# A change to a kernel

A Trainium2 kernel in raw Bass. Each change is traced through the code before it is run; then its result is given, and at the end why.

## The inputs

From the reference program:

~~~python
kernel_name = 'mk_xattn_seq_d2_seqx_r4_e37ab4'
~~~

The reference program's inputs, by name, type and shape:

~~~text
x: float32 [32, 128, 512]
ctx_2048: float32 [32, 128, 512]
mask_Bx1xSxS2_ff0: float32 [32, 1, 128, 128]
L0_xattn_w_qk: float32 [128, 128]
L0_xattn_w_v: float32 [128, 128]
L0_xattn_b_v: float32 [128]
L0_xattn_w_t: float32 [128, 128]
L0_xattn_b_t: float32 [128]
L1_xattn_Wq: float32 [512, 512]
L1_xattn_bq: float32 [512]
L1_xattn_Wk: float32 [512, 128]
L1_xattn_bk: float32 [128]
L1_xattn_Wv: float32 [512, 128]
L1_xattn_bv: float32 [128]
L1_xattn_Wo: float32 [512, 512]
L1_xattn_bo: float32 [512]
L1_xattn_gamma: float32 [512]
L1_xattn_beta: float32 [512]
~~~

## The kernel

This version passes the check below. Parts that the changes do not touch are left out, as marked.

~~~python
from contextlib import ExitStack
import numpy as np
import concourse.bass as bass
from concourse import mybir
F32 = mybir.dt.float32
F32R = mybir.dt.float32r
I32 = mybir.dt.int32
ALU = mybir.AluOpType
ACT = mybir.ActivationFunctionType
AX = mybir.AxisListType
P = 128
B = 32
PAIRS = B // 2
N = 512
KC = N // P
# ... lines 16 to 20 left out
LN_EPS = 1e-6
ONE = P
A0 = P + 2
# ... lines 24 to 34 stand in the diff
LN_CONSTANTS = (1.0 / N, LN_EPS, 0.25, -0.5, 1.5)
C_ALL = C_LN + len(LN_CONSTANTS)
GEN_USES = ()
WIDE_USES = (
# ... lines 39 to 41 left out
def ring(uses, first, slots, stages, past):
    at, held = past
# ... lines 44 to 52 left out
def build_xattn(nc, x, ctx, mask, w_qk, w_v, w_t, b_t, Wq, Wk, Wv, Wo, bo, gamma, beta, columns, consts, out):
    es = ExitStack()
    with es:
        def sb(name, shape, dt=F32):
            return es.enter_context(nc.sbuf_tensor(name, shape, dt))
        def ps(name, shape):
            return es.enter_context(nc.psum_tensor(name, shape, F32))
# ... lines 60 to 72 stand in the diff
        gram_l = sb("gram_l", [P, P], F32R)
        cw_h = sb("cw_h", [P, CW], F32R)
        cw_l = sb("cw_l", [P, CW], F32R)
        cb_s = sb("cb_s", [P, X0])
        att = sb("att", [P, 2, KC, N])
        setup = att[:].rearrange("p a b n -> p (a b n)")
        cw_s = setup[:, 4 * N:4 * N + CW]
        wqk_s, wv_s, wt_s, wtT_s = (setup[:, 5 * N + n * P:5 * N + (n + 1) * P] for n in range(4))
        late = sb("late", [P, 2, 2, N])
# ... lines 82 to 86 left out
        wo_h = sb("wo_h", [P, G, N], F32R)
        wo_l = sb("wo_l", [P, G, N], F32R)
        bq_s = sb("bq_s", [P, G])
        bo_b = sb("bo_b", [P, N])
        gamma_b = sb("gamma_b", [P, N])
# ... lines 92 to 97 stand in the diff
        mk = sb("mk", [P, 2, P])
        xh = sb("xh", [P, 2, N], F32R)
        xl = sb("xl", [P, 2, N], F32R)
        yh = sb("yh", [P, 2, N], F32R)
        yl = sb("yl", [P, 2, N], F32R)
        zh = sb("zh", [P, 2, N], F32R)
        zl = sb("zl", [P, 2, N], F32R)
        ta = sb("ta", [P, 2, KC, CW])
# ... lines 106 to 134 left out
        at = sb("at", [P, N])
        ath = sb("ath", [P, G, P], F32R)
        atl = sb("atl", [P, G, P], F32R)
        bns = sb("bns", [P, 2, 6])
        mv = sb("mv", [P, 2, 2])
        nv = sb("nv", [P, 8, 2])
# ... lines 141 to 147 stand in the diff
            qh_done=4, xr_done=2, prob_done=16, side_done=4, ath_done=2, nrm_done=2,
            zl_done=2, negmax_done=8, rowinv_done=2, colneg_done=2, colinv_done=2, pre_done=8,
            x2_done=2, x2l_done=2, etl_done=2, kl_done=1, ql_done=4, max_done=16, mrow_done=3, mrep_done=1, dinv_done=2,
            at_done=2, atl_done=2, res_done=2, bns_done=2, ln_sums=1, ln_guess=1,
        )
        sem = {k: es.enter_context(nc.semaphore(k)) for k in SEMS}
        x_in = es.enter_context(nc.semaphore("x_in"))
        y_in = es.enter_context(nc.semaphore("y_in"))
        mask_in = es.enter_context(nc.semaphore("mask_in"))
        qstack_in = [es.enter_context(nc.semaphore(f"qstack_in{p}")) for p in range(KV // 2)]
        maxrow_in = [es.enter_context(nc.semaphore(f"maxrow_in{p}")) for p in range(KV // 2)]
        dens_in = es.enter_context(nc.semaphore("dens_in"))
        values_in = es.enter_context(nc.semaphore("values_in"))
        kstack_in = es.enter_context(nc.semaphore("kstack_in"))
# ... lines 162 to 175 stand in the diff
        wq_high = es.enter_context(nc.semaphore("wq_high"))
        wq_ready = es.enter_context(nc.semaphore("wq_ready"))
        wo_high = es.enter_context(nc.semaphore("wo_high"))
# ... lines 179 to 185 stand in the diff
        def wait(eng, name, pair, n):
            value = pair * SEMS[name] + (n + 1)
            if isinstance(value, int) and value <= 0:
                return
            eng.wait_ge(sem[name], value)
        RELEASE = {}
        for j in range(2):
            RELEASE[f"z{j}"] = ("zl_done", j, 0)
            RELEASE[f"et{j}"] = ("etl_done", j, 1)
            RELEASE[f"r{j}"] = ("xr_done", j, 2)
            RELEASE[f"wo{j}"] = ("res_done", j, 2)
            for k in range(4):
                RELEASE[f"tva{j}{k}"] = ("ta_raw", 4 * j + k, 1)
                RELEASE[f"en{j}{k}"] = ("exp_done", 4 * j + k, 1)
            for h in range(2):
                RELEASE[f"b{j}{h}"] = ("pre_done", 4 * j + 2 * h + 1, 1)
            for odd in range(2):
                RELEASE[f"o{j}{odd}"] = ("side_done", 2 * j + odd, 2)
            for kv in range(KV):
                RELEASE[f"st{j}{kv}"] = ("prob_done", 8 * j + kv, 2)
        for g in range(G):
            RELEASE[f"q{g}"] = ("ql_done", g, 2)
            for p in range(KV // 2):
# ... lines 209 to 214 stand in the diff
            gen, gen_past = ring(GEN_USES, 0, GEN_SLOTS, stages, past[0])
            wide, wide_past = ring(WIDE_USES, GEN_SLOTS, WIDE_SLOTS, stages, past[1])
            return {**gen, **wide}, (gen_past, wide_past)
        def slot(plan, name):
            return plan[name][0]
        def wait_slot(eng, plan, name, i, have=None):
            _, prev, back = plan[name]
            if prev is not None:
                signal, n, stage = RELEASE[prev]
                if have is not None and have[0] == signal:
# ... lines 225 to 231 stand in the diff
        assert [p[0] for p in full_past] == [p[0] for p in past]
        NEXT_TO_LAST, past = plans((1, 2), full_past)
        LAST, past = plans((2,), past)
        block = es.enter_context(nc.Block())
        @block.sync
        def _(sp):
            def load_x(pair):
                sp.dma_start(xs[:], x[bass.ts(pair, 2)].rearrange("b c n -> c b n")).then_inc(x_in, 16)
            def load_y(pair):
                sp.dma_start(ys[:], ctx[bass.ts(pair, 2)].rearrange("b c n -> c b n")).then_inc(y_in, 16)
            def load_mask(pair):
                sp.dma_start(mk[:], mask[bass.ts(pair, 2)].rearrange("b o l s -> l (b o) s")).then_inc(mask_in, 16)
            def store(pair, j):
                if j == 1 and isinstance(pair, int) and pair == PAIRS - 1:
                    sp.wait_ge(last_rows, 3)
                else:
                    wait(sp, "out_ready", pair, j)
                sp.dma_start(out[bass.ds(pair * 2 + j, 1)].rearrange("b l h -> l b h"),
                             outb[:, j:j + 1, :]).then_inc(out_sem[j], 16)
            def stack_q(q):
                wait(sp, "ql_done", q, G - 1)
                wait(sp, "st_ps", q - 1, 15)
                for p in range(KV // 2):
                    for part, src in enumerate((qh, ql, qh)):
                        sp.dma_start(qstack[32 * part:32 * part + 32, p].bitcast(F32),
                                     src[32 * p:32 * p + 32].bitcast(F32)).then_inc(qstack_in[p], 16)
            def stack_maxima(q):
                wait(sp, "mrep_done", q, 0)
                for p in range(KV // 2):
                    sp.dma_start(qstack[96:96 + MROWS, p].bitcast(F32),
                                 mrep[MROWS * p:MROWS * (p + 1)].bitcast(F32).unsqueeze(1).broadcast_to([MROWS, 2, G, P])
                                 ).then_inc(maxrow_in[p], 16)
            def gather_denominators(q, j):
                wait(sp, "side_done", q, 2 * j + 1)
                for odd in range(2):
                    sp.dma_start(dens[odd:P:2], sides[1 - odd:P:2, odd]).then_inc(dens_in, 16)
            def gather_values(q, j):
                sp.wait_ge(dens_in, (2 * q + j + 1) * 32)
                sp.dma_start(sides[1:P:2, 0], sides[1:P:2, 1]).then_inc(values_in, 16)
            def stack_k(i):
                wait(sp, "kb_done", i, 0)
                wait(sp, "kp_done", i, 0)
                wait(sp, "st_ps", i - 1, 15)
                for p in range(KV // 2):
                    rows, heads = slice(32 * p, 32 * p + 32), slice(2 * p, 2 * p + 2)
                    for part, src in enumerate((kph[rows], kph[rows], kpl[rows])):
                        sp.dma_start(kstack[32 * part:32 * part + 32, :, heads].bitcast(F32),
                                     src.bitcast(F32)).then_inc(kstack_in, 16)
            def load_late_weights():
                sp.dma_start(stage_w, Wq.rearrange("(k p) n -> p k n", p=P)).then_inc(wq_in, 16)
                for dst, src in ((bo_b, bo), (gamma_b, gamma), (beta_b, beta)):
# ... lines 283 to 288 stand in the diff
            def next_y(i):
                wait(sp, "y_split", i, 1)
                wait(sp, "et_ps", i, 1)
                load_y(i + 1)
            def next_mask(i):
                if not isinstance(i, int) or i > 0:
                    sp.wait_ge(mask_in, i * 16)
                wait(sp, "st_ps", i - 1, 15)
                load_mask(i)
            def iteration(i, load_next, s1, s2, s3, setup=False):
                if load_next:
                    next_x(i)
                if setup:
# ... lines 302 to 310 left out
                if s1:
                    next_mask(i)
# ... lines 313 to 329 stand in the diff
            sp.dma_start(all_masks, mask.rearrange("b o l s -> (b o l s)").rearrange("(p f) -> p f", p=P)
                         ).then_inc(allmask_in, 16)
            iteration(0, True, True, False, False, setup=True)
            iteration(1, True, True, True, False)
            iteration(2, True, True, True, True)
            with sp.Fori(3, PAIRS - 1) as i:
# ... lines 336 to 338 left out
            iteration(PAIRS + 1, False, False, False, True)
            for j in range(2):
# ... lines 341 to 348 stand in the diff
                wait(pool, "tva_ps", i - 1, 4 * j + 3)
                nc.gpsimd.tensor_tensor(xh[:, j], xs[:, j], one_col, ALU.mult).then_inc(sem["xh_done"], 1)
                wait(pool, "xh_done", i, j)
                nc.gpsimd.tensor_tensor(xl[:, j], xs[:, j], xh[:, j].bitcast(F32), ALU.subtract
                                        ).then_inc(sem["x_split"], 1)
            def split_y(i, j):
                if j == 0:
                    pool.wait_ge(y_in, i * 16 + 16)
                wait(pool, "en_ps", i - 1, 4 * j + 3)
                nc.gpsimd.tensor_tensor(yh[:, j], ys[:, j], one_col, ALU.mult).then_inc(sem["yh_done"], 1)
                wait(pool, "yh_done", i, j)
                nc.gpsimd.tensor_tensor(yl[:, j], ys[:, j], yh[:, j].bitcast(F32), ALU.subtract
                                        ).then_inc(sem["y_split"], 1)
            def spread_k(i):
# ... lines 363 to 366 left out
                nc.gpsimd.tensor_tensor(kph[:], kh[:].bitcast(F32).unsqueeze(2).broadcast_to(shape),
                                        parity.unsqueeze(1).unsqueeze(3).broadcast_to(shape), ALU.mult
                                        ).then_inc(sem["kb_done"], 1)
                nc.gpsimd.tensor_tensor(kpl[:], kl[:].bitcast(F32).unsqueeze(2).broadcast_to(shape),
                                        parity.unsqueeze(1).unsqueeze(3).broadcast_to(shape), ALU.mult
                                        ).then_inc(sem["kp_done"], 1)
            def add_bias(i, j, h):
                wait(pool, "ta_raw", i, 4 * j + 2 * h + 1)
                part = ta[:, j, 2 * h:2 * h + 2, 0:X0]
                nc.gpsimd.tensor_tensor(part, part, cb_s[:].unsqueeze(1).broadcast_to([P, 2, X0]), ALU.add
                                        ).then_inc(sem["ta_done"], 1)
            def scale_values(i, j):
                wait(pool, "rowinv_done", i, j)
                wait(pool, "ta_done", i, 2 * j + 1)
                part = ta[:, j, :, 0:BW]
                nc.gpsimd.tensor_tensor(part, part, rowinv[:, j].unsqueeze(2).broadcast_to([P, KC, BW]), ALU.mult
                                        ).then_inc(sem["tv_done"], 1)
            def residual_bias(q, j):
                wait(pool, "xr_done", q, j)
                nc.gpsimd.tensor_tensor(res[:, j], res[:, j], bo_b[:], ALU.add).then_inc(sem["xrb_done"], 1)
            def scale_shift(q, j):
                wait(pool, "nrm_done", q, j)
                nc.gpsimd.tensor_tensor(outb[:, j], outb[:, j], gamma_b[:], ALU.mult).then_inc(sem["gam_done"], 1)
                wait(pool, "gam_done", q, j)
                nc.gpsimd.tensor_tensor(outb[:, j], outb[:, j], beta_b[:], ALU.add).then_inc(sem["out_ready"], 1)
            def variance(q):
                step = [0]
                def link(ins):
                    ins.then_inc(sem["ln_var"], 1)
                    wait(pool, "ln_var", q, step[0])
# ... lines 397 to 402 left out
                link(op(dev, bns[:, :, 1], bns[:, :, 4], ALU.subtract))
                op(t, mv[:, :, 1], per_n, ALU.mult)
                link(op(dev, dev, dev, ALU.mult))
# ... lines 406 to 410 left out
            def newton_root(q):
                step = [0]
                def link(ins):
                    ins.then_inc(sem["ln_step"], 1)
                    wait(pool, "ln_step", q, step[0])
# ... lines 416 to 419 left out
                for old, new in ((yi[:].bitcast(F32), nv[:, 2]), (nv[:, 2], nv[:, 3]), (nv[:, 3], nv[:, 6])):
                    link(op(t, old, old, ALU.mult))
                    link(op(dev, t, half, ALU.mult))
                    link(op(t, dev, three_halves, ALU.add))
                    link(op(new, t, old, ALU.mult))
                link(op(shift, shift, nv[:, 6], ALU.mult))
            def x2_low(i, j):
                wait(pool, "x2h_done", i, j)
                wait(pool, "v_ps", i, 0)
                nc.gpsimd.tensor_tensor(x2l[:, :, j], x2[:, :, j], x2h[:, :, j].bitcast(F32), ALU.subtract).then_inc(sem["x2l_done"], 1)
            def at_low(q, j):
                wait(pool, "ath_done", q, j)
                wait(pool, "wo_ps", q, j - 1)
                nc.gpsimd.tensor_tensor(atl[:], at[:].rearrange("p (g l) -> p g l", g=G), ath[:].bitcast(F32), ALU.subtract
                   ).then_inc(sem["atl_done"], 1)
            def iteration(i, s1, s2, s3, split_next):
# ... lines 436 to 439 left out
                if split_next:
                    split_x(i + 1, 0)
# ... lines 442 to 447 left out
                if split_next:
                    split_x(i + 1, 1)
# ... lines 450 to 465 left out
                if split_next:
                    split_y(i + 1, 0)
                    split_y(i + 1, 1)
# ... lines 469 to 478 stand in the diff
            pool.wait_ge(rows_in, 16 * 3)
            iteration(1, True, True, False, True)
# ... lines 481 to 485 left out
            iteration(PAIRS + 1, False, False, True, False)
        @block.tensor
# ... lines 488 to 503 stand in the diff
                mm(o, gram_h[:], xl[:, j], start=False, stop=False)
# ... lines 505 to 510 stand in the diff
                mm(o[:, 0:CW], a, cw_h[:], start=True, stop=False)
                mm(o[:, 0:CW], b, cw_h[:], start=False, stop=False)
                mm(o[:, 0:X0], a, cw_l[:, 0:X0], start=False, stop=True).then_inc(sem["tva_ps"], 1)
            def energy(i, plan, j, n):
                name = f"en{j}{n}"
                if n == 0:
                    wait(pe, "zl_done", i, j)
                    wait(pe, "y_split", i, j)
                wait_slot(pe, plan, name, i)
                o = banks[:, slot(plan, name)]
                a, b = yh[:, j, bass.ts(n, P)], yl[:, j, bass.ts(n, P)]
                mm(o, a, zh[:, j], start=True, stop=False)
                mm(o, a, zl[:, j], start=False, stop=False)
                mm(o, b, zh[:, j], start=False, stop=True).then_inc(sem["en_ps"], 1)
            def attend(i, plan, j, h):
                name = f"b{j}{h}"
                if h == 0:
                    wait(pe, "tv_done", i, j)
                wait_slot(pe, plan, name, i)
                for half in range(2):
                    m = 2 * h + half
                    o = banks[:, slot(plan, name), half * 256:half * 256 + BW]
                    for n in range(KC):
                        last = mm(o, att[:, j, n, bass.ts(m, P)], ta[:, j, n, 0:BW], start=n == 0, stop=n == KC - 1)
                last.then_inc(sem["b_ps"], 1)
            def ctx_transpose(i, plan, j):
                name = f"et{j}"
                if j == 0:
                    pe.wait_ge(y_in, i * 16 + 16)
                wait_slot(pe, plan, name, i)
                for k in range(KC):
                    last = nc.tensor.transpose(banks[:, slot(plan, name), bass.ts(k, P)], ys[:, j, bass.ts(k, P)], ident)
                last.then_inc(sem["et_ps"], 1)
            def kv_project(i, plan, name, n, done):
                if isinstance(i, int) and i == 0:
# ... lines 546 to 548 left out
                o = banks[:, slot(plan, name), 0:2 * P]
                for k in range(KC):
                    mm(o, wkv_h[:, n, k], eth[:, k], start=k == 0, stop=False)
                    mm(o, wkv_h[:, n, k], etl[:, k], start=False, stop=False)
                    last = mm(o, wkv_l[:, n, k], eth[:, k], start=False, stop=k == KC - 1)
                last.then_inc(sem[done], 1)
            def v_transpose(i, plan):
                wait(pe, "vts_done", i, 0)
                wait_slot(pe, plan, "vt", i)
                for j in range(2):
                    last = nc.tensor.transpose(banks[:, slot(plan, "vt"), bass.ts(j, P)], vts[:, j], ident)
                last.then_inc(sem["vt_ps"], 1)
            def q_project(q, plan, i, g):
# ... lines 562 to 565 left out
                o = banks[:, slot(plan, name), 0:2 * P]
# ... lines 567 to 578 left out
            def max_scores(q, plan, i, g, masked):
                wait(pe, "ql_done", q, g)
                if g == 0:
                    wait(pe, "kb_done", q, 0)
# ... lines 583 to 598 left out
            def max_spread(q, plan, i):
                wait(pe, "mrow_done", q, 2)
                wait_slot(pe, plan, "m", i)
                mm(banks[:, slot(plan, "m")], mrow[:].rearrange("x p j t m -> x (p j t m)"),
                   ident_r[:].unsqueeze(1).broadcast_to([P, G, P]), start=True, stop=True).then_inc(sem["m_ps"], 1)
# ... lines 604 to 639 left out
            def iteration(i, plan, s0, s1, s2, masked):
# ... lines 641 to 704 left out
                    v_transpose(i, plan)
                    attend(i, plan, 1, 0)
                    attend(i, plan, 1, 1)
# ... lines 708 to 720 stand in the diff
            def rest(masked):
                if masked:
                    pe.wait_ge(mask_in, 16)
                iteration(1, SECOND, True, True, True, masked)
# ... lines 725 to 739 left out
        def _(act):
            ident_f, copy_f, exp_f = ACT.Identity, ACT.Copy, ACT.Exp
            def z_high(i, plan, j):
                wait(act, "z_ps", i + 1, j)
# ... lines 744 to 749 stand in the diff
                                     bias=negmax[:, j, n:n + 1], accum_out=rowsum[:, j, n:n + 1]
                                     ).then_inc(sem["exp_done"], 1)
            def tva_raw(i, plan, j, k):
# ... lines 753 to 755 left out
                nc.scalar.activation(ta[:, j, k], banks[:, slot(plan, f"tva{j}{k}"), 0:CW], copy_f
                                     ).then_inc(sem["ta_raw"], 1)
            def ctx_high(i, plan, j):
                wait(act, "et_ps", i, j)
                wait(act, "q_ps", i - 1, 3)
# ... lines 761 to 766 stand in the diff
                                     ident_f, bias=bk_s).then_inc(sem["kh_done"], 1)
            def v_biased(i, plan):
                wait(act, "v_ps", i, 0)
                wait(act, "vt_ps", i - 1, 0)
                nc.scalar.activation(vts[:], banks[:, slot(plan, "v"), 0:2 * P].rearrange("p (j s) -> p j s", j=2),
                                     ident_f, bias=bv_s).then_inc(sem["vts_done"], 1)
# ... lines 773 to 778 stand in the diff
                    nc.scalar.activation(dst[:, :, odd, odd:2 * HD:2], src[:, :, odd], copy_f
                                         ).then_inc(sem["v2_done"], 1)
            def x2_high(i, j):
                wait(act, "x2_done", i, j)
                wait(act, "v_ps", i, 0)
                nc.scalar.activation(x2h[:, :, j], x2[:, :, j], copy_f).then_inc(sem["x2h_done"], 1)
            def q_high(q, plan, g):
                wait(act, "q_ps", q, g)
                wait(act, "st_ps", q - 1, 15)
                nc.scalar.activation(qh[:, :, g], banks[:, slot(plan, f"q{g}"), 0:2 * P].rearrange("p (j l) -> p j l", j=2),
                                     ident_f, bias=bq_s[:, g:g + 1]).then_inc(sem["qh_done"], 1)
            def residual(q, plan, j):
                wait(act, "r_ps", q, j)
                wait(act, "nrm_done", q - 1, j)
                nc.scalar.activation(res[:, j], banks[:, slot(plan, f"r{j}")], copy_f).then_inc(sem["xr_done"], 1)
            def exp_scores(q, plan, j, kv):
                wait(act, "st_ps", q, 8 * j + kv)
                odd, p = kv // 4, kv % 4
                if p == 0:
                    wait(act, "o_ps", q, 2 * (j - 1) + odd)
                    if isinstance(q, int) and q == 0 and j == 0:
                        act.wait_ge(wo_ready, 1)
                nc.scalar.activation(prob[:, 2 * p + odd], banks[:, slot(plan, f"st{j}{kv}")], exp_f
                                     ).then_inc(sem["prob_done"], 1)
            def keep_sums(q, plan, j, odd):
                wait(act, "o_ps", q, 2 * j + odd)
                wait(act, "at_done", q, j - 1)
                nc.scalar.activation(sides[:, odd], banks[:, slot(plan, f"o{j}{odd}")], copy_f
                                     ).then_inc(sem["side_done"], 1)
            def at_high(q, j):
                wait(act, "at_done", q, j)
                wait(act, "wo_ps", q, j - 1)
                nc.scalar.activation(ath[:], at[:].rearrange("p (g l) -> p g l", g=G), copy_f
                                     ).then_inc(sem["ath_done"], 1)
            def normalise(q, j):
                wait(act, "ln_step", q, 12)
                store_before = q * 16
                if not isinstance(store_before, int) or store_before > 0:
# ... lines 817 to 824 left out
            def query_weights_high():
                act.wait_ge(wq_in, 16)
                nc.scalar.activation(wq_h[:].rearrange("p k g c -> p k (g c)"), stage_w, copy_f, scale=SCALE
                                     ).then_inc(wq_high, 1)
            def out_weights_high():
                act.wait_ge(wo_in, 16)
                nc.scalar.activation(wo_h[:], stage_o, copy_f).then_inc(wo_high, 1)
            def iteration(i, plan, s0, s1, s2, s3, setup=False):
# ... lines 833 to 867 left out
                if setup:
# ... lines 869 to 895 left out
                if setup:
                    query_weights_high()
                    sum_masks(1)
# ... lines 899 to 907 stand in the diff
            with act.Fori(3, PAIRS - 1) as i:
                iteration(i, FULL, True, True, True, True)
# ... lines 910 to 913 left out
        def _(dve):
            tt, stt, cp = nc.vector.tensor_tensor, nc.vector.scalar_tensor_tensor, nc.vector.tensor_copy
# ... lines 916 to 947 stand in the diff
                    wq_h[:].bitcast(F32).rearrange("p k g c -> p k (g c)"), ALU.mult, ALU.subtract
                    ).then_inc(wq_ready, 1)
            def setup_flag_marks():
# ... lines 951 to 958 stand in the diff
                tt(zl[:, j], banks[:, slot(plan, f"z{j}")], zh[:, j].bitcast(F32), ALU.subtract
                   ).then_inc(sem["zl_done"], 1)
            def energy_max(i, plan, j, n):
                wait(dve, "en_ps", i, 4 * j + n)
                wait(dve, "exp_done", i - 1, 4 * j + n)
                nc.vector.tensor_reduce(negmax[:, j, n:n + 1], banks[:, slot(plan, f"en{j}{n}")],
                                        AX.X, ALU.max, negate=True).then_inc(sem["negmax_done"], 1)
            def row_inverse(i, j):
                wait(dve, "exp_done", i, 4 * j + 3)
                wait(dve, "tv_done", i - 1, j)
                nc.vector.reciprocal(rowinv[:, j], rowsum[:, j]).then_inc(sem["rowinv_done"], 1)
            def layer0_out(i, plan, j):
                wait(dve, "b_ps", i, 2 * j + 1)
                first, second = slot(plan, f"b{j}0"), slot(plan, f"b{j}1")
                assert second == first + 1
                att_v = banks[:, first:first + 2].rearrange("p a (b c) -> p (a b) c", b=2)
                nc.vector.tensor_scalar(colneg[:, j], att_v[:, :, ONE], -1.0, -COL_EPS, ALU.mult, ALU.add
# ... lines 976 to 979 left out
                for m in range(KC):
                    stt(ta[:, j, m, A0:A0 + P], att_v[:, m, 0:P], colinv[:, j, m:m + 1], ta[:, j, m, A0:A0 + P],
                        ALU.mult, ALU.add).then_inc(sem["pre_done"], 1)
# ... lines 983 to 985 left out
                stt(x2[:, :, j], ta[:, j, :, A0:A0 + P], 0.0, ta[:, j, :, X0:CW], ALU.max, ALU.add
                    ).then_inc(sem["x2_done"], 1)
            def ctx_low(i, plan, j):
                wait(dve, "eth_done", i, j)
                wait(dve, "q_ps", i - 1, 3)
                tt(etl[:, :, j], banks[:, slot(plan, f"et{j}")].rearrange("p (k s) -> p k s", k=KC),
                   eth[:, :, j].bitcast(F32), ALU.subtract).then_inc(sem["etl_done"], 1)
            def k_low(i, plan):
                wait(dve, "kh_done", i, 0)
                wait(dve, "kp_done", i - 1, 0)
                stt(kl[:], banks[:, slot(plan, "k"), 0:2 * P].rearrange("p (j s) -> p j s", j=2), bk_s,
                    kh[:].bitcast(F32), ALU.add, ALU.subtract).then_inc(sem["kl_done"], 1)
            def q_low(q, plan, g):
                wait(dve, "qh_done", q, g)
                wait(dve, "st_ps", q - 1, 15)
                stt(ql[:, :, g], banks[:, slot(plan, f"q{g}"), 0:2 * P].rearrange("p (j l) -> p j l", j=2),
                    bq_s[:, g:g + 1], qh[:, :, g].bitcast(F32), ALU.add, ALU.subtract).then_inc(sem["ql_done"], 1)
            def score_max(q, plan, g, p):
# ... lines 1004 to 1006 left out
                nc.vector.tensor_reduce(maxima[:, 0, p, :, 2 * g:2 * g + 2],
                                        banks[:, slot(plan, f"mx{g}{p}")].rearrange("x (j o s) -> x j o s", j=2, o=2),
                                        AX.X, ALU.max, negate=True).then_inc(sem["max_done"], 1)
            def max_split(q):
# ... lines 1011 to 1015 left out
                red(high, heads.unsqueeze(3), AX.X, ALU.max).then_inc(sem["mrow_done"], 1)
                wait(dve, "mrow_done", q, 0)
                red(minus_high, high.bitcast(F32).unsqueeze(3), AX.X, ALU.max, negate=True).then_inc(sem["mrow_done"], 1)
                wait(dve, "mrow_done", q, 1)
                with nc.allow_low_precision(reason="two addends whose difference is rounded once, as the low part"):
                    red(low, maxima[:].rearrange("x t p j m -> x (p j) m t"), AX.X, ALU.add).then_inc(sem["mrow_done"], 1)
            def max_rows(q, plan):
                wait(dve, "m_ps", q, 0)
                wait(dve, "st_ps", q - 1, 15)
                tt(mrep[:], banks[:, slot(plan, "m")].rearrange("p (g l) -> p g l", g=G),
                   gmask.unsqueeze(2).broadcast_to([P, G, P]), ALU.mult).then_inc(sem["mrep_done"], 1)
# ... lines 1027 to 1029 left out
            def weigh_out(q, j):
# ... lines 1031 to 1033 left out
                tt(at[:], sides[:, 0], dens[:], ALU.mult).then_inc(sem["at_done"], 1)
            def residual_add(q, plan, j):
                wait(dve, "wo_ps", q, j)
                wait(dve, "xrb_done", q, j)
                tt(res[:, j], banks[:, slot(plan, f"wo{j}")], res[:, j], ALU.add).then_inc(sem["res_done"], 1)
            def row_statistics(q, j):
                wait(dve, "res_done", q, j)
                wait(dve, "ln_var", q - 1, 5)
                nc.vector.bn_stats(bns[:, j], res[:, j]).then_inc(sem["bns_done"], 1)
            def root_guess(q):
                wait(dve, "ln_var", q, 5)
                nc.vector.tensor_scalar(yi[:], nv[:, 0].bitcast(I32), -0.5, 1597463007.0, ALU.mult, ALU.add
                                        ).then_inc(sem["ln_guess"], 1)
            def finish_last_rows():
                q = PAIRS - 1
                wait(dve, "ln_step", q, 12)
                dve.wait_ge(out_sem[1], q * 16)
                nc.vector.tensor_scalar(outb[:, 1], res[:, 1], nv[:, 6, 1:2], nv[:, 7, 1:2], ALU.mult, ALU.add
                                        ).then_inc(last_rows, 1)
                dve.wait_ge(last_rows, 1)
                tt(outb[:, 1], outb[:, 1], gamma_b[:], ALU.mult).then_inc(last_rows, 1)
                dve.wait_ge(last_rows, 2)
                tt(outb[:, 1], outb[:, 1], beta_b[:], ALU.add).then_inc(last_rows, 1)
            def iteration(i, past, plan, s0, s1, s2, s3, setup=False):
                q = i - 1
                if s3:
                    residual_add(i - 2, past, 1)
                    row_statistics(i - 2, 1)
                if s2:
                    q_low(q, plan, 0)
                    q_low(q, plan, 1)
                if s1:
# ... lines 1066 to 1071 stand in the diff
                    q_low(q, plan, 2)
                if s1:
                    energy_max(i, plan, 0, 1)
# ... lines 1075 to 1106 left out
                    layer0_out(i, plan, 0)
                if s0:
                    z_low(i, plan, 0)
# ... lines 1110 to 1116 stand in the diff
                    inverse_denominators(q, 1)
# ... lines 1118 to 1127 stand in the diff
                iteration(i, FULL, FULL, True, True, True, True)
            iteration(PAIRS - 1, FULL, NEXT_TO_LAST, False, True, True, True)
            iteration(PAIRS, NEXT_TO_LAST, LAST, False, False, True, True)
            iteration(PAIRS + 1, LAST, None, False, False, False, True)
            finish_last_rows()
def shape_constants():
    c = np.zeros((P, C_ALL), np.float32)
    c[:, C_ID:C_ID + P] = np.eye(P)
# ... lines 1136 to 1142 stand in the diff
            c[pair * MROWS + row, C_GMASK + g] = 1.0
            c[3 * 32 + row, C_MODD + 2 * j + odd] = 1.0
    c[:, C_LN:C_ALL] = LN_CONSTANTS
    return c
def kernel(x, ctx_2048, mask_Bx1xSxS2_ff0, L0_xattn_w_qk, L0_xattn_w_v, L0_xattn_b_v, L0_xattn_w_t, L0_xattn_b_t,
# ... lines 1148 to 1151 left out
    wq = np.asarray(L1_xattn_Wq).reshape(N, KV, G, HD).transpose(0, 2, 1, 3).reshape(N, N)
    wo = np.asarray(L1_xattn_Wo).reshape(KV // 2, 2, G, HD, N).transpose(2, 0, 3, 1, 4).reshape(N, N)
    bq = np.asarray(L1_xattn_bq).reshape(KV, G, HD).transpose(0, 2, 1).reshape(P, G)
    columns = np.concatenate([bq] + [np.asarray(b).reshape(P, 1) for b in (L1_xattn_bk, L1_xattn_bv, L0_xattn_b_v)], 1)
    arrays = {
# ... lines 1157 to 1159 left out
        "in_columns": columns, "shape_constants": shape_constants(),
# ... lines 1161 to 1164 left out
    out = nc.dram_tensor("out_x", (B, P, N), F32, kind="ExternalOutput").ap()
# ... lines 1166 to 1168 left out
~~~

## The check

Each version is built for the chip and then run in the instruction-level simulator with its race detector on. The run must end, and the outputs must be finite and agree with the reference within bounds. A version can fail by a data race, a semaphore race, a deadlock, NaN or inf, wrong values, a read of memory that it has not written, or a refusal by the build. The simulator fills memory that was never written with NaN and refuses most reads of bytes that still belong to an earlier tile.

## Change 1, to the kernel above

~~~diff
--- before.py
+++ after.py
@@ -24,11 +24,12 @@
 X0 = A0 + P
 CW = X0 + P
 BW = P + 2
+GRAM_BANK, SETUP_BANK = 7, 6
 MROWS = 2 * 2 * G * 2
 C_ID = 0
 C_KVMASK = C_ID + P
 C_ONES = C_KVMASK + KV
-C_GMASK = C_ONES + 1
+C_GMASK = C_ONES
 C_ODD = C_GMASK + G
 C_MODD = C_ODD + 2
 C_LN = C_MODD + 4
@@ -60,13 +61,14 @@
         cst = sb("cst", [P, C_ALL])
         ident = cst[:, C_ID:C_ID + P]
         kvmask = cst[:, C_KVMASK:C_KVMASK + KV]
-        ones = cst[:, C_ONES:C_ONES + 1]
         gmask = cst[:, C_GMASK:C_GMASK + G]
         parity = cst[:, C_ODD:C_ODD + 2]
         row_heads = cst[96:96 + MROWS, C_MODD:C_MODD + 4]
         per_n, ln_eps, quarter, minus_half, three_halves = (
             cst[:, c:c + 1].broadcast_to([P, 2]) for c in range(C_LN, C_ALL))
         ident_r = sb("ident_r", [P, P], F32R)
+        one = sb("one", [P, 1])
+        warm = sb("warm", [P, 1])
         cols = sb("cols", [P, G + 3])
         bq_raw, bk_s, bv_s, b0_s = cols[:, 0:G], cols[:, G:G + 1], cols[:, G + 1:G + 2], cols[:, G + 2:G + 3]
         gram_h = sb("gram_h", [P, P], F32R)
@@ -92,6 +94,7 @@
         beta_b = sb("beta_b", [P, N])
         mask_sums = sb("mask_sums", [P, 2])
         flag_col = sb("flag_col", [P, 2])
+        flag_row = sb("flag_row", [1, 2 * P])
         flag_i = sb("flag_i", [1, 1], I32)
         xs = sb("xs", [P, 2, N])
         ys = sb("ys", [P, 2, N])
@@ -141,7 +144,7 @@
         yi = sb("yi", [P, 2], I32)
         banks = ps("banks", [P, GEN_SLOTS + WIDE_SLOTS, N])
         SEMS = dict(
-            xh_done=2, x_split=2, yh_done=2, y_split=2, kb_done=1, kp_done=1, ta_done=4, tv_done=2, xrb_done=2, gam_done=2, out_ready=2, ln_var=6, ln_step=13,
+            cw_copied=1, xh_done=2, x_split=2, yh_done=2, y_split=2, kb_done=1, kp_done=1, ta_done=4, tv_done=2, xrb_done=2, gam_done=2, out_ready=2, ln_var=6, ln_step=13,
             z_ps=2, tva_ps=8, et_ps=2, k_ps=1, v_ps=1, vt_ps=1, en_ps=8, b_ps=4,
             q_ps=4, r_ps=2, mx_ps=16, m_ps=1, st_ps=16, o_ps=4, wo_ps=2,
             zh_done=2, exp_done=8, ta_raw=8, eth_done=2, kh_done=1, vts_done=1, v2_done=4, x2h_done=2,
@@ -162,14 +165,22 @@
         out_sem = [es.enter_context(nc.semaphore(f"out_done{j}")) for j in range(2)]
         cst_in = es.enter_context(nc.semaphore("constants_in"))
         wqk_in = es.enter_context(nc.semaphore("wqk_in"))
+        wt_in = es.enter_context(nc.semaphore("wt_in"))
         w0_in = es.enter_context(nc.semaphore("layer0_weights_in"))
         wkv_in = es.enter_context(nc.semaphore("wkv_in"))
         wq_in = es.enter_context(nc.semaphore("wq_in"))
         wo_in = es.enter_context(nc.semaphore("wo_in"))
         rows_in = es.enter_context(nc.semaphore("rows_in"))
         allmask_in = es.enter_context(nc.semaphore("allmask_in"))
-        setup_pe = es.enter_context(nc.semaphore("setup_pe"))
-        setup_dve = es.enter_context(nc.semaphore("setup_dve"))
+        one_ready = es.enter_context(nc.semaphore("one_ready"))
+        gram_ps = es.enter_context(nc.semaphore("gram_ps"))
+        gram_high = es.enter_context(nc.semaphore("gram_high"))
+        gram_ready = es.enter_context(nc.semaphore("gram_ready"))
+        wt_ps = es.enter_context(nc.semaphore("wt_ps"))
+        wt_copied = es.enter_context(nc.semaphore("wt_copied"))
+        vt_bias_ps = es.enter_context(nc.semaphore("vt_bias_ps"))
+        cw_sides = es.enter_context(nc.semaphore("cw_sides"))
+        cw_high = es.enter_context(nc.semaphore("cw_high"))
         cw_ready = es.enter_context(nc.semaphore("cw_ready"))
         wkv_high = es.enter_context(nc.semaphore("wkv_high"))
         wkv_ready = es.enter_context(nc.semaphore("wkv_ready"))
@@ -179,7 +190,7 @@
         wo_ready = es.enter_context(nc.semaphore("wo_ready"))
         mask_sums_done = es.enter_context(nc.semaphore("mask_sums_done"))
         flag_marks = es.enter_context(nc.semaphore("flag_marks"))
-        flag_ps = es.enter_context(nc.semaphore("flag_ps"))
+        flags_in = es.enter_context(nc.semaphore("flags_in"))
         last_rows = es.enter_context(nc.semaphore("last_rows"))
         flag_ready = es.enter_context(nc.semaphore("flag_ready"))
         v2_ones = es.enter_context(nc.semaphore("v2_ones"))
@@ -209,6 +220,7 @@
                 RELEASE[f"mx{g}{p}"] = ("max_done", 4 * g + p, 2)
         RELEASE["m"] = ("mrep_done", 0, 2)
         RELEASE["vt"] = ("v2_done", 3, 1)
+        RELEASE["setup"] = ("cw_copied", 0, -1)
         RELEASE["k"] = ("kl_done", 0, 1)
         RELEASE["v"] = ("vts_done", 0, 1)
         def plans(stages, past):
@@ -225,7 +237,7 @@
                     if (1 - back - stage) * SEMS[signal] + n <= have[1] * SEMS[signal] + have[2]:
                         return
                 wait(eng, signal, i - back + 1 - stage, n)
-        START, past = plans((0,), ((0, {}), (0, {})))
+        START, past = plans((0,), ((0, {}), (0, {SETUP_BANK: ("setup", 0)})))
         FIRST, past = plans((0, 1), past)
         SECOND, past = plans((0, 1, 2), past)
         FULL, full_past = plans((0, 1, 2), past)
@@ -283,6 +295,10 @@
                     sp.dma_start(dst[:], src.partition_broadcast(P)).then_inc(rows_in, 16)
                 sp.wait_ge(mask_sums_done, 1)
                 sp.dma_start(stage_o, Wo.rearrange("(g p) n -> p g n", g=G)).then_inc(wo_in, 16)
+            def gather_flags():
+                sp.wait_ge(flag_marks, 1)
+                with nc.allow_non_contiguous_dma(reason="one mark of each partition"):
+                    sp.dma_start(flag_row[:], flag_col[:]).then_inc(flags_in, 16)
             def next_x(i):
                 wait(sp, "x_split", i, 1)
                 load_x(i + 1)
@@ -313,17 +329,15 @@
                 if s2:
                     gather_denominators(i - 1, 0)
                     gather_values(i - 1, 0)
+                if setup:
+                    gather_flags()
                 if s1:
                     stack_k(i)
                 if s2:
                     gather_denominators(i - 1, 1)
                     gather_values(i - 1, 1)
+            load_x(0)
             sp.dma_start(wqk_s, w_qk).then_inc(wqk_in, 16)
-            load_x(0)
-            sp.dma_start(cst[:], consts).then_inc(cst_in, 16)
-            for dst, src in ((wt_s, w_t), (wv_s, w_v), (cols[:], columns),
-                             (cb_s[:, A0:A0 + P], b_t.partition_broadcast(P))):
-                sp.dma_start(dst, src).then_inc(w0_in, 16)
             load_y(0)
             sp.dma_start(stage_kv[:, 0], Wk.rearrange("(k p) n -> p k n", p=P)).then_inc(wkv_in, 16)
             sp.dma_start(stage_kv[:, 1], Wv.rearrange("(k p) n -> p k n", p=P)).then_inc(wkv_in, 16)
@@ -341,8 +355,10 @@
                 sp.wait_ge(out_sem[j], 16 * PAIRS)
         @block.gpsimd
         def _(pool):
-            one_col = ones.broadcast_to([P, N])
+            one_col = one.broadcast_to([P, N])
+            nc.gpsimd.memset(one[:], 1.0).then_inc(one_ready, 1)
             nc.gpsimd.memset(v2[:], 1.0).then_inc(v2_ones, 1)
+            pool.wait_ge(one_ready, 1)
             def split_x(i, j):
                 if j == 0:
                     pool.wait_ge(x_in, i * 16 + 16)
@@ -469,10 +485,15 @@
                 if s2:
                     at_low(i - 1, 1)
             pool.wait_ge(cst_in, 16)
-            for j in range(2):
-                split_x(0, j)
-            for j in range(2):
-                split_y(0, j)
+            nc.gpsimd.tensor_copy(cw_s[:, X0:CW], ident).then_inc(cw_sides, 1)
+            pool.wait_ge(y_in, 16)
+            wait(pool, "yh_done", 0, 0)
+            nc.gpsimd.tensor_tensor(yh[:, 1], ys[:, 1], one_col, ALU.mult).then_inc(sem["yh_done"], 1)
+            wait(pool, "yh_done", 0, 1)
+            wait(pool, "y_split", 0, 0)
+            nc.gpsimd.tensor_tensor(yl[:, 1], ys[:, 1], yh[:, 1].bitcast(F32), ALU.subtract).then_inc(sem["y_split"], 1)
+            pool.wait_ge(wt_copied, 1)
+            nc.gpsimd.tensor_copy(cw_s[:, A0:X0], wtT_s).then_inc(cw_sides, 1)
             iteration(0, True, False, False, True)
             pool.wait_ge(wo_high, 1)
             nc.gpsimd.tensor_tensor(wo_l[:], stage_o, wo_h[:].bitcast(F32), ALU.subtract).then_inc(wo_ready, 1)
@@ -488,16 +509,14 @@
         def _(pe):
             mm = nc.tensor.matmul
             pe.wait_ge(wqk_in, 16)
-            mm(banks[:, 0, 0:P], wqk_s, wqk_s, start=True, stop=True)
-            pe.wait_ge(w0_in, 16 * 4)
+            mm(banks[:, GRAM_BANK, 0:P], wqk_s, wqk_s, start=True, stop=True).then_inc(gram_ps, 1)
             pe.wait_ge(cst_in, 16)
-            nc.tensor.transpose(banks[:, 4, 0:P], wt_s, ident).then_inc(setup_pe, 1)
-            pe.wait_ge(setup_dve, 2)
-            mm(banks[:, 5, 0:P], wv_s, wtT_s, start=True, stop=True)
-            mm(banks[:, 6, 0:P], b0_s.broadcast_to([P, P]), wtT_s, start=True, stop=True).then_inc(setup_pe, 1)
-            pe.wait_ge(setup_dve, 3)
+            pe.wait_ge(wt_in, 16)
+            nc.tensor.transpose(banks[:, SETUP_BANK, 0:P], wt_s, ident).then_inc(wt_ps, 1)
             def z_project(i, plan, j):
                 wait(pe, "x_split", i + 1, j)
+                if isinstance(i, int) and i == -1 and j == 0:
+                    pe.wait_ge(gram_ready, 1)
                 wait_slot(pe, plan, f"z{j}", i)
                 o = banks[:, slot(plan, f"z{j}")]
                 mm(o, gram_h[:], xh[:, j], start=True, stop=False)
@@ -505,6 +524,8 @@
                 mm(o, gram_l[:], xh[:, j], start=False, stop=True).then_inc(sem["z_ps"], 1)
             def tva_project(i, plan, j, k):
                 name = f"tva{j}{k}"
+                if isinstance(i, int) and i == 0 and j == 0 and k == 0:
+                    pe.wait_ge(cw_ready, 1)
                 wait_slot(pe, plan, name, i)
                 o = banks[:, slot(plan, name)]
                 a, b = xh[:, j, bass.ts(k, P)], xl[:, j, bass.ts(k, P)]
@@ -708,13 +729,12 @@
                 if s2:
                     out_project(q, plan, i, 1)
             iteration(-1, START, True, False, False, False)
-            pe.wait_ge(cw_ready, 1)
+            pe.wait_ge(wt_copied, 1)
+            pe.wait_ge(w0_in, 16 * 3)
+            mm(banks[:, SETUP_BANK, 0:P], wv_s, wtT_s, start=True, stop=True)
+            mm(banks[:, SETUP_BANK, P:2 * P], b0_s.broadcast_to([P, P]), wtT_s, start=True, stop=True
+               ).then_inc(vt_bias_ps, 1)
             iteration(0, FIRST, True, True, False, False)
-            pe.wait_ge(flag_marks, 1)
-            wait_slot(pe, SECOND, WIDE_USES[0][0], 1)
-            flag = banks[0:1, slot(SECOND, WIDE_USES[0][0]), 0:1]
-            mm(flag, flag_col[:, 0:1], ones[:, 0:1], start=True, stop=False)
-            mm(flag, flag_col[:, 1:2], ones[:, 0:1], start=False, stop=True).then_inc(flag_ps, 1)
             pe.wait_ge(wq_ready, 1)
             pe.wait_ge(flag_ready, 1)
             any_mask = pe.value_load(flag_i[0:1, 0:1], min_val=0, max_val=1)
@@ -744,6 +764,8 @@
                 wait(act, "en_ps", i, 4 * j + 3)
                 nc.scalar.activation(zh[:, j], banks[:, slot(plan, f"z{j}")], copy_f).then_inc(sem["zh_done"], 1)
             def exp_energy(i, plan, j, n):
+                if isinstance(i, int) and i == 0 and j == 1 and n == 0:
+                    act.wait_ge(cw_ready, 1)
                 wait(act, "negmax_done", i, 4 * j + n)
                 wait(act, "b_ps", i - 1, 2 * j + 1)
                 nc.scalar.activation(att[:, j, n], banks[:, slot(plan, f"en{j}{n}")], exp_f,
@@ -761,6 +783,8 @@
                 nc.scalar.activation(eth[:, :, j], banks[:, slot(plan, f"et{j}")].rearrange("p (k s) -> p k s", k=KC),
                                      copy_f).then_inc(sem["eth_done"], 1)
             def k_high(i, plan):
+                if isinstance(i, int) and i == 0:
+                    act.wait_ge(w0_in, 16 * 3)
                 wait(act, "k_ps", i, 0)
                 wait(act, "kb_done", i - 1, 0)
                 nc.scalar.activation(kh[:], banks[:, slot(plan, "k"), 0:2 * P].rearrange("p (j s) -> p j s", j=2),
@@ -773,6 +797,8 @@
             def v_place(i, plan, j):
                 wait(act, "vt_ps", i, 0)
                 wait(act, "o_ps", i - 1, 3)
+                if isinstance(i, int) and i == 0 and j == 0:
+                    act.wait_ge(v2_ones, 1)
                 src = banks[:, slot(plan, "vt"), bass.ts(j, P)].rearrange("p (k o d) -> p k o d", o=2, d=HD)
                 dst = v2[:, j].rearrange("p (k o) c -> p k o c", o=2)
                 for odd in range(2):
@@ -899,9 +925,21 @@
                     out_weights_high()
                 if s2:
                     at_high(q, 1)
-            act.wait_ge(w0_in, 16 * 4)
-            act.wait_ge(v2_ones, 1)
+            act.dma_start(cst[:], consts).then_inc(cst_in, 16)
+            act.dma_start(wt_s, w_t).then_inc(wt_in, 16)
+            for dst, src in ((wv_s, w_v), (cols[:], columns), (cb_s[:, A0:A0 + P], b_t.partition_broadcast(P))):
+                act.dma_start(dst, src).then_inc(w0_in, 16)
+            act.wait_ge(one_ready, 1)
+            nc.scalar.activation(warm[:], one[:], exp_f)
+            act.wait_ge(x_in, 16)
+            for j in range(2):
+                nc.scalar.activation(xh[:, j], xs[:, j], copy_f).then_inc(sem["xh_done"], 1)
+            act.wait_ge(y_in, 16)
+            nc.scalar.activation(yh[:, 0], ys[:, 0], copy_f).then_inc(sem["yh_done"], 1)
             iteration(-1, START, True, False, False, False)
+            act.wait_ge(sem["cw_copied"], 1)
+            act.wait_ge(cw_sides, 2)
+            nc.scalar.activation(cw_h[:], cw_s, copy_f).then_inc(cw_high, 1)
             iteration(0, FIRST, True, True, False, False, setup=True)
             iteration(1, SECOND, True, True, True, False)
             iteration(2, FULL, True, True, True, True)
@@ -916,32 +954,36 @@
             nc.vector.memset(cw_s[:, ONE:A0], 0.0)
             nc.vector.memset(cb_s[:, ONE:ONE + 1], 1.0)
             nc.vector.memset(cb_s[:, ONE + 1:ONE + 2], 0.0)
-            dve.wait_ge(setup_pe, 1)
-            cp(gram_h[:], banks[:, 0, 0:P]).then_inc(setup_dve, 1)
-            cp(wtT_s, banks[:, 4, 0:P]).then_inc(setup_dve, 1)
-            dve.wait_ge(setup_dve, 1)
-            tt(gram_l[:], banks[:, 0, 0:P], gram_h[:].bitcast(F32), ALU.subtract).then_inc(setup_dve, 1)
-            dve.wait_ge(cst_in, 16)
-            cp(cw_s[:, X0:CW], ident)
-            cp(cw_s[:, A0:X0], banks[:, 4, 0:P])
-            dve.wait_ge(setup_pe, 2)
-            cp(cb_s[:, 0:P], banks[:, 6, 0:P])
-            cp(cw_s[:, 0:P], banks[:, 5, 0:P]).then_inc(setup_dve, 1)
-            dve.wait_ge(setup_dve, 4)
-            cp(cw_h[:], cw_s).then_inc(setup_dve, 1)
-            dve.wait_ge(setup_dve, 5)
-            tt(cw_l[:], cw_s, cw_h[:].bitcast(F32), ALU.subtract).then_inc(cw_ready, 1)
-            def setup_kv_weights():
+            dve.wait_ge(gram_ps, 1)
+            cp(gram_h[:], banks[:, GRAM_BANK, 0:P]).then_inc(gram_high, 1)
+            dve.wait_ge(gram_high, 1)
+            tt(gram_l[:], banks[:, GRAM_BANK, 0:P], gram_h[:].bitcast(F32), ALU.subtract).then_inc(gram_ready, 1)
+            def setup_splits():
+                for j in range(2):
+                    wait(dve, "xh_done", 0, j)
+                    tt(xl[:, j], xs[:, j], xh[:, j].bitcast(F32), ALU.subtract).then_inc(sem["x_split"], 1)
+                dve.wait_ge(wt_ps, 1)
+                cp(wtT_s, banks[:, SETUP_BANK, 0:P]).then_inc(wt_copied, 1)
+                wait(dve, "yh_done", 0, 0)
+                tt(yl[:, 0], ys[:, 0], yh[:, 0].bitcast(F32), ALU.subtract).then_inc(sem["y_split"], 1)
+            def setup_columns():
+                dve.wait_ge(vt_bias_ps, 1)
+                cp(cb_s[:, 0:P], banks[:, SETUP_BANK, P:2 * P])
+                cp(cw_s[:, 0:P], banks[:, SETUP_BANK, 0:P]).then_inc(sem["cw_copied"], 1)
+                dve.wait_ge(cw_high, 1)
+                tt(cw_l[:], cw_s, cw_h[:].bitcast(F32), ALU.subtract).then_inc(cw_ready, 1)
+            def setup_selectors():
                 cp(ident_r[:], ident)
                 for j in range(2):
                     cp(kstack[96:96 + MROWS, j].rearrange("m (p o) s -> m p o s", o=2),
                        row_heads[:, 2 * j:2 * j + 2].unsqueeze(1).unsqueeze(3).broadcast_to([MROWS, KV // 2, 2, P]))
+            def setup_kv_weights():
                 dve.wait_ge(wkv_in, 16 * 2)
                 cp(wkv_h[:], stage_kv).then_inc(wkv_high, 1)
                 dve.wait_ge(wkv_high, 1)
                 tt(wkv_l[:], stage_kv, wkv_h[:].bitcast(F32), ALU.subtract).then_inc(wkv_ready, 1)
             def setup_query_weights():
-                dve.wait_ge(w0_in, 16 * 4)
+                dve.wait_ge(w0_in, 16 * 3)
                 nc.vector.tensor_scalar(bq_s[:], bq_raw, SCALE, None, ALU.mult)
                 dve.wait_ge(wq_high, 1)
                 stt(wq_l[:].rearrange("p k g c -> p k (g c)"), stage_w, SCALE,
@@ -951,8 +993,8 @@
                 dve.wait_ge(mask_sums_done, 2)
                 nc.vector.tensor_scalar(flag_col[:], mask_sums[:], 0.0, None, ALU.not_equal).then_inc(flag_marks, 1)
             def setup_flag_value():
-                dve.wait_ge(flag_ps, 1)
-                nc.vector.tensor_scalar(flag_i[:], banks[0:1, slot(SECOND, WIDE_USES[0][0]), 0:1], 1.0, None, ALU.min).then_inc(flag_ready, 1)
+                dve.wait_ge(flags_in, 16)
+                nc.vector.tensor_reduce(flag_i[:], flag_row[:], AX.X, ALU.max).then_inc(flag_ready, 1)
             def z_low(i, plan, j):
                 wait(dve, "zh_done", i + 1, j)
                 wait(dve, "en_ps", i, 4 * j + 3)
@@ -1066,6 +1108,8 @@
                     energy_max(i, plan, 0, 0)
                 if s3:
                     root_guess(i - 2)
+                if setup:
+                    setup_kv_weights()
                 if s2:
                     for p in range(KV // 2):
                         score_max(q, plan, 0, p)
@@ -1110,7 +1154,9 @@
                     z_low(i, plan, 1)
                 if setup:
                     setup_query_weights()
+                    setup_selectors()
                     setup_flag_marks()
+                    setup_flag_value()
                 if s2:
                     residual_add(q, plan, 0)
                     row_statistics(q, 0)
@@ -1118,10 +1164,10 @@
                     weigh_out(q, 1)
                 if s1:
                     layer0_out(i, plan, 1)
+            setup_splits()
             iteration(-1, None, START, True, False, False, False)
-            setup_kv_weights()
+            setup_columns()
             iteration(0, START, FIRST, True, True, False, False, setup=True)
-            setup_flag_value()
             iteration(1, FIRST, SECOND, True, True, True, False)
             iteration(2, SECOND, FULL, True, True, True, True)
             with dve.Fori(3, PAIRS - 1) as i:
@@ -1136,7 +1182,6 @@
     for k in range(KV):
         c[HD * k:HD * (k + 1), C_KVMASK + k] = 1.0
         c[HD * k:HD * (k + 1), C_ODD + k % 2] = 1.0
-    c[:, C_ONES] = 1.0
     for pair in range(KV // 2):
         for row in range(MROWS):
             j, g, odd = row // (4 * G), row // 2 % G, row % 2
~~~

### Trace

1. Hunks in order.
   - Constants: `GRAM_BANK, SETUP_BANK = 7, 6`; `C_GMASK = C_ONES` drops the ones column. `ones` goes; `one`, `warm` and `flag_row` arrive.
   - Semaphores: `cw_copied` joins SEMS; `setup_pe`, `setup_dve` and `flag_ps` are replaced by one semaphore per event; `wt_in` splits from `w0_in` (now three DMAs).
   - `RELEASE["setup"]` and the START past record bank 6.
   - SP: adds `gather_flags`, drops five small loads and loads x first.
   - Pool: memsets `one`, copies two parts of `cw_s`, splits only y half 1 of pair 0.
   - PE: gram in bank 7, transpose in bank 6, Wv and bias products in bank 6 after iteration -1; the flag matmuls go.
   - ACT: issues the small loads, a warm-up exp, pair 0's `xh` and `yh[:, 0]`, and `cw_h`.
   - DVE: `setup_splits`, `setup_columns`, later kv and selector setup, flag reduced by `tensor_reduce`.

2. Constants. KVMASK is followed directly by GMASK, and ODD, MODD and LN follow from it. `c[:, C_ONES] = 1.0` is removed, so the first gmask column is not overwritten. The new `one` is written by `memset(one[:], 1.0)`; Pool waits for `one_ready` 1 before its uses, and ACT before `warm`. The result of `warm` has no reader.

3. Bank 7. PE writes the gram and increments `gram_ps`. DVE waits for 1, copies `gram_h`, waits for `gram_high`, then subtracts and increments `gram_ready`. Bank 7 is not in the START past, so does a later PE write meet these reads? `z_project` at i=-1, j=0 has `pe.wait_ge(gram_ready, 1)`, and every later bank use follows on PE. It closes, and also orders the reads of `gram_h` and `gram_l`.

4. Bank 6. The transpose increments `wt_ps`; DVE copies `wtT_s` and increments `wt_copied`; PE waits for that before overwriting columns 0:P. The second `start=True` matmul writes P:2P. By the Trainium skill's PSUM page it clears the bank's bits but not the data, and the first group is already complete. DVE reads both after `vt_bias_ps`, and its second copy increments `cw_copied`.

5. Reuse of bank 6 goes through `wait(eng, signal, i - back + 1 - stage, n)` with stage -1. A use in START (i=-1, stage 0) belongs to pair 0, since i+1-0=0. The same formula puts a stage -1 use of pair 0 at i=-2, the call before START. At i=0 that is back=2: 0-2+1+1=0, so the target is 1, which DVE reaches. Were back 1, the target would be 2 and never met. The aging lines of `ring` are left out; past `(…, 0)` fits the call before START, so nothing printed shows the bad case.

6. Does that wait make a cycle? DVE runs `setup_splits`, iteration -1, then `setup_columns`, which needs `vt_bias_ps`, issued by PE before iteration 0. It then needs `cw_high`: ACT after `cw_copied` 1 and `cw_sides` 2. Pool gives the two after `cst_in`, yh half 1, `y_split` 1 from DVE, and `wt_copied`. All come from earlier setup. No cycle.

7. `cw_s` bytes: DVE writes 0:128 and 128:130, Pool 130:258 and 258:386. ACT waits for both engines before `cw_h`; DVE waits for `cw_high` before `cw_l`. `cw_s` lies at att flat 4N, that is j=1, n=0; the weights lie at j=1, n=1. Can `exp_energy` overwrite them early? ACT has `act.wait_ge(cw_ready, 1)` at i=0, j=1, n=0. `cw_ready` follows the cw reads, the PE products through `vt_bias_ps`, and Pool's copy of `wtT_s` through `cw_sides`. It closes.

8. Shared counters. For pair 0 ACT raises `xh_done` to 2 and DVE raises `x_split` to 2. Pool's `split_x(1, 0)` waits for `tva_ps` 4, which follows both on PE, so 3 cannot precede 2. `yh_done`: ACT makes 1; Pool waits for 1 before its increment. `y_split`: DVE makes 1; Pool waits for 1 before making 2. Each value has one producer. Reload of `ys` waits for `y_split` 2, which Pool gives after seeing DVE's 1; `xs` waits for `x_split` 2 from DVE after its reads. Ordered.

9. Removed DVE wait on `cst_in`: `setup_selectors` reads `ident` and `row_heads`. DVE has waited for `wt_ps`, which PE issued after `cst_in`; ordered. `cols` and `cb_s` DMAs: PE waits for `w0_in` 48 before iteration 0, and ACT in `k_high`, DVE in `setup_query_weights`; `add_bias` on Pool follows `ta_raw`, hence `tva_ps`, hence PE's wait and `cw_ready`.

10. `setup_kv_weights` now follows `energy_max(0, …, 0, 0)`. Could PE reach `kv_project` before `energy(0,0)` and block? `kv_project` consumes `etl`, which `ctx_low` writes later on DVE than that `energy_max` in every iteration. The working steady loop therefore has the energy first on PE. It closes.

11. `setup_selectors` writes `ident_r` and kstack rows 96 up, while `stack_k` fills rows 0:96. `max_spread` and the scores run from iteration 1, after `flag_ready`, which DVE issues later in its in-order queue.

12. Flags. DVE increments `flag_marks`; SP copies `flag_col` to `flag_row` and reaches `flags_in` 16; DVE reduces to `flag_i`. DVE now stalls on SP inside iteration 0. SP's printed earlier waits are `x_split`, `y_split`, `et_ps` and `mask_sums_done`; `gather_flags` stands before `stack_k(0)`. None needs DVE's following `layer0_out(0, 1)`. The marks are 0 or 1, so the maximum converted to int32 equals the old test. The two sides are `[1, 256]` and `[128, 2]`, both 256 elements; the Trainium skill's DMA page reports transfers with the sides' dims split differently, and the builder's view is not printed.

13. Operands: Pool touches no PSUM; narrow PSUM writes are absent; the DMAs issue from ACT and SP. `one.broadcast_to` is called on the tensor rather than on `one[:]`; no printed line refuses it. SBUF grows by 1032 bytes a partition; the total cannot be formed from the printed lines.

14. Forecast: no ordering or value fault is met. The riskiest access is the reuse of bank 6, closed by `RELEASE["setup"] = ("cw_copied", 0, -1)`, with hidden aging and two builder acceptances (steps 12 and 13) as residual risk. A pass is expected.

Verdict before the run: it passes the check (chance of passing: 75 in 100).

### Result

The version passed the check.

## Why change 1 passed

A near version failed with a data race:

~~~text
RaceCondition: Single-core race (core 0)
READ(ys) without proper synchronization with prior op WRITE(ys) that updates y_in to 16, but this READ only waited on y_in >= 0. The prior op is SDMA packets on HWDGE queue of SP (qSPDynamicHW) engines 0,1,2,3,4,5,6,7,8,9,10,11,12,13,14,15 (#2 on engine 0).
Prior Instruction I-54 :  SP DMACopy out=[dt.float32@ys_set:[[1024, 128], [512, 2], [1, 512]]] in=[dt.float32@in_ctx_set:[[512, 128], [65536, 2], [1, 512]]] queue=qSPDynamicHW mode=Copy oob_is_err=True cce_op=AluOpType.bypass single_packet=False ant_dge_precooked=True  update:S[y_in]+=16
[cut]
~~~

From that version to this one:

~~~diff
--- before.py
+++ after.py
@@ -487,5 +487,10 @@
             pool.wait_ge(cst_in, 16)
             nc.gpsimd.tensor_copy(cw_s[:, X0:CW], ident).then_inc(cw_sides, 1)
-            split_y(0, 1)
+            pool.wait_ge(y_in, 16)
+            wait(pool, "yh_done", 0, 0)
+            nc.gpsimd.tensor_tensor(yh[:, 1], ys[:, 1], one_col, ALU.mult).then_inc(sem["yh_done"], 1)
+            wait(pool, "yh_done", 0, 1)
+            wait(pool, "y_split", 0, 0)
+            nc.gpsimd.tensor_tensor(yl[:, 1], ys[:, 1], yh[:, 1].bitcast(F32), ALU.subtract).then_inc(sem["y_split"], 1)
             pool.wait_ge(wt_copied, 1)
             nc.gpsimd.tensor_copy(cw_s[:, A0:X0], wtT_s).then_inc(cw_sides, 1)
~~~

The riskiest place is pair 0's y split, shared by three engines. ACT executes `act.wait_ge(y_in, 16)`, writes `yh[:, 0]` and raises `yh_done` to 1. DVE subtracts half 0, and Pool does half 1. Pool's `pool.wait_ge(y_in, 16)` and `wait(pool, "yh_done", 0, 0)` put its first read of `ys[:, 1]` after the load. `wait(pool, "y_split", 0, 0)` makes DVE's increment the first.

The near version called `split_y(0, 1)`. There the `y_in` wait stands under `if j == 0:`, so j=1 skips it. The `en_ps` wait has value -8 + 8 = 0, at which `wait` returns. Pool could therefore read `ys` with nothing on the load, and the message reports a read of that kind: it "only waited on y_in >= 0" after I-54. The reader is cut off, so Pool's multiply is the likely one. Pool could also have raised `yh_done` first and let DVE's half 0 subtraction through early.

The rule comes from the message and the Trainium skill's DMA page: only the full 16 means all data landed. On a chip the near version could use stale `ys`; not run there.

The trace in hindsight. The forecast was right. Step 8 decided it: it ordered `yh_done` and `y_split` one producer at a time. It did not quote Pool's `y_in` wait, but the `yh_done` wait it named also orders the load, because ACT raises that after `y_in` 16.

Step 13 is false: "SBUF grows by 1032 bytes a partition". `one` 4, `warm` 4 and `flag_row` 1024 make 1032, but `cst` loses one column of 4 bytes, so the declared net is 1028.

The pass settles for the simulator the doubts over `one.broadcast_to`, the `[1, 256]` from `[128, 2]` DMA, and the hidden aging of bank 6. Step 5 (aging in `ring`) and step 10 (PE and DVE iteration order) rested on left-out lines.

To carry over. When a helper's first half moves to another engine, check which waits stand only under `if j == 0` and must be restated before the remaining half. Check also that each value of a shared counter that a wait takes as one engine's increment still has one producer.
